# A change to a kernel

A Trainium2 kernel in raw Bass. Each change is traced through the code before it is run; then its result is given, and at the end why.

## The inputs

From the reference program:

~~~python
kernel_name = 'mk_dlrm_tower_d1_rec_r8_baf3f6'
~~~

The reference program's inputs, by name, type and shape:

~~~text
dense_ctx: float32 [512, 16]
ids: int32 [512, 39]
tbl_0: float32 [125000, 16]
tbl_1: float32 [1250, 16]
tbl_2: float32 [125000, 16]
tbl_3: float32 [125000, 16]
tbl_4: float32 [1000, 16]
tbl_5: float32 [1000, 16]
tbl_6: float32 [1000, 16]
tbl_7: float32 [12500, 16]
tbl_8: float32 [125000, 16]
tbl_9: float32 [125000, 16]
tbl_10: float32 [125000, 16]
tbl_11: float32 [1000, 16]
tbl_12: float32 [1250, 16]
tbl_13: float32 [12500, 16]
tbl_14: float32 [125000, 16]
tbl_15: float32 [125000, 16]
tbl_16: float32 [1000, 16]
tbl_17: float32 [1250, 16]
tbl_18: float32 [12500, 16]
tbl_19: float32 [1250, 16]
tbl_20: float32 [1250, 16]
tbl_21: float32 [1250, 16]
tbl_22: float32 [12500, 16]
tbl_23: float32 [125000, 16]
tbl_24: float32 [12500, 16]
tbl_25: float32 [12500, 16]
tbl_26: float32 [1000, 16]
tbl_27: float32 [1250, 16]
tbl_28: float32 [1000, 16]
tbl_29: float32 [12500, 16]
tbl_30: float32 [1000, 16]
tbl_31: float32 [1000, 16]
tbl_32: float32 [125000, 16]
tbl_33: float32 [125000, 16]
tbl_34: float32 [1000, 16]
tbl_35: float32 [1250, 16]
tbl_36: float32 [125000, 16]
tbl_37: float32 [12500, 16]
tbl_38: float32 [12500, 16]
W_top1: float32 [272, 512]
b_top1: float32 [512]
W_top2: float32 [512, 256]
b_top2: float32 [256]
W_top3: float32 [256, 1]
L0_rec_W0: float32 [128, 1521]
L0_rec_W1: float32 [128, 4992]
~~~

## The kernel

This version passes the check below. Parts that the changes do not touch are left out, as marked.

~~~python
from contextlib import ExitStack
import numpy as np
import concourse.bass as bass
from concourse import mybir
F32 = mybir.dt.float32
F32R = mybir.dt.float32r
I32 = mybir.dt.int32
ALU = mybir.AluOpType
ACT = mybir.ActivationFunctionType
P = 128
B, F, D, H = 512, 39, 16, 128
M1, M2, DENSE = 512, 256, 16
TILES = B // P
CB = 512 // D
COLS = P // CB
ALL = TILES * COLS
NG, GB = 4, 8
GF = F + 1
CHUNKS = 6
LEFT = F * (F + 1) // 2 - CHUNKS * P
STEPS = 4
SLOTS = COLS * STEPS
END = ALL * STEPS
SIZES = [125000, 1250, 125000, 125000, 1000, 1000, 1000, 12500, 125000, 125000, 125000, 1000, 1250, 12500,
         125000, 125000, 1000, 1250, 12500, 1250, 1250, 1250, 12500, 125000, 12500, 12500, 1000, 1250, 1000,
# ... lines 26 to 38 stand in the diff
LO = 64
ROWS = LO + F
# ... lines 41 to 53 stand in the diff
    return [p % 32 for p in range(96)] + [32 + (p % 7) for p in range(21)] + extra
def pair_tables():
    base = base_fields()
    want = [CHUNKS * base.count(v) + (v < LEFT) for v in range(F)]
    out = [{v} | {(v + s) % F for s in range(1, F // 2 + 1)} for v in range(F)]
    while True:
        over = [v for v in range(F) if len(out[v]) > want[v]]
# ... lines 61 to 83 left out
SPLIT_X_AT = {split_step(k): k for k in range(1, ALL)}
TURN_AT = {STEPS * (k + 1) + (1 if k + 2 <= LATE_COLS else 0): k for k in range(ALL)}
def t_uses():
    uses = [("base", 0)]
    for n in range(END + 1):
        if n in BASE_AT:
            uses.append(("base", BASE_AT[n]))
        if n in TURN_AT:
            uses.append(("xT", TURN_AT[n]))
    return uses
# ... lines 94 to 118 stand in the diff
        def sb(name, shape, dt=F32):
            return ctx.enter_context(nc.sbuf_tensor(name, shape, dt))
        def ps(name, shape):
# ... lines 122 to 139 stand in the diff
        ident_sb = sb("ident_sb", [P, P])
        base_sb = sb("base_sb", [P, 2, 512])
        prod = sb("prod", [P, STEPS, 2, 512])
        prod_hi = sb("prod_hi", [P, STEPS, 2, 512], F32R)
        prod_lo = sb("prod_lo", [P, LAST, 2, 512], F32R)
        w0_hi = sb("w0_hi", [P, CHUNKS + 1, H], F32R)
        w0_lo = sb("w0_lo", [P, CHUNKS, H], F32R)
        w1_sb = sb("w1_sb", [P, F, H])
        x1_sb = sb("x1_sb", [P, 2, 512])
        x1T_hi = sb("x1T_hi", [P, COLS, NG, H], F32R)
        x1T_lo = sb("x1T_lo", [P, COLS, NG, H], F32R)
        e_diag = [sb(f"e_diag{i}", [P, GB, NG, 2 * GF], F32R) for i in range(COLS)]
        gram_sb = sb("gram_sb", [P, GF, P])
        z1T = sb("z1T", [P, B])
        z2T = sb("z2T", [P, B])
        dense3_r = sb("dense3_r", [LROWS, B], F32R)
        wt1_sb = sb("wt1_sb", [P, 2, M1])
        wt1d3_r = sb("wt1d3_r", [LROWS, M1], F32R)
        wt2_sb = sb("wt2_sb", [P, M1 // P, M2])
# ... lines 159 to 179 stand in the diff
        dense3_sb, wt1d3_sb = z1T[0:LROWS, :], z2T[0:LROWS, :]
        wt1_hi, wt1_lo = prod_hi[:, 0, :, :], prod_lo[:, 0, :, :]
# ... lines 182 to 187 left out
        h1_lo = x1T_lo_flat[:, 0:4 * E].rearrange("p (k n) -> p k n", n=E)
# ... lines 189 to 194 left out
        sel_ps = [ps(f"sel_ps{i}", [P, 2, 512]) for i in range(2)]
        xt_pair = ps("xt_ps", [P, 2, 512])
        x1_ps, t_ps = xt_pair[:, 0, :], xt_pair[:, 1, :]
        gz_pair = ps("gz_ps", [P, 2, 512])
# ... lines 199 to 204 left out
        ids_in = sem("ids_in")
        index_ready = sem("index_ready")
        consts_in = sem("consts_in")
# ... lines 208 to 210 left out
        keys_in = sem("keys_in")
        small_a_in = sem("small_a_in")
        looked_up = [sem(f"looked_up{k}") for k in range(ALL)]
        small_stored = [sem(f"small_stored{t}") for t in range(TILES)]
        rows_stored = [sem(f"rows_stored{k}") for k in range(ALL)]
        x_in = [sem(f"x_in{i}") for i in range(BUFS)]
        x_small_in = [sem(f"x_small_in{i}") for i in range(BUFS)]
        rows_hi_done = sem("rows_hi_done")
        rows_lo_done = sem("rows_lo_done")
# ... lines 220 to 231 stand in the diff
        sel_ready = sem("sel_ready")
        w0_sum = sem("w0_sum")
# ... lines 234 to 236 left out
        emb_hi_done = sem("emb_hi_done")
        emb_lo_done = sem("emb_lo_done")
        emb_stored = sem("emb_stored")
# ... lines 240 to 248 left out
        diag_in = [sem(f"diag_in{i}") for i in range(COLS)]
# ... lines 250 to 270 left out
        y_out = sem("y_out")
        block = ctx.enter_context(nc.Block())
# ... lines 273 to 308 stand in the diff
                    sp.wait_ge(g_done, (t - 1) * SLOTS + NG * (c + 1))
                for k in range(GB):
# ... lines 311 to 383 stand in the diff
                return sel_r[0:ROWS, c * P:(c + 1) * P]
            def t_turn(use):
                if use != T_USES[0]:
                    pe.wait_ge(t_free, t_count(use) - 1)
            def base_rows(k):
# ... lines 389 to 392 left out
                nc.tensor.matmul(t_ps, selector(0), embT[:, k % 2, :], start=True, stop=True).then_inc(t_full, 1)
# ... lines 394 to 412 left out
            def main(n):
                k, s = divmod(n, STEPS)
                if n == 0:
                    pe.wait_ge(w0_ready, 1)
                if s == 0 and k > 0:
                    pe.wait_ge(x1_taken, k)
                pe.wait_ge(lo_done, n + 1)
                if s < LAST:
                    for a in range(2):
                        i = 2 * s + a
                        hi, lo = prod_hi[:, s, a, :], prod_lo[:, s, a, :]
                        nc.tensor.matmul(x1_ps, w0_hi[:, i, :], hi, start=(i == 0), stop=False)
                        nc.tensor.matmul(x1_ps, w0_hi[:, i, :], lo, start=False, stop=False)
                        mm = nc.tensor.matmul(x1_ps, w0_lo[:, i, :], hi, start=False, stop=False)
                else:
                    mm = nc.tensor.matmul(x1_ps, w0_hi[0:LROWS, CHUNKS, :], prod_hi[0:LROWS, s, 0, :],
                                          start=False, stop=True)
                mm.then_inc(main_done, 1)
            def gram(i):
                t, c, g = i // SLOTS, i // NG % COLS, i % NG
                if g == 0:
                    pe.wait_ge(t_free, t_count(("xT", i // NG)))
                    pe.wait_ge(diag_in[c], (t + 1) * 16 * GB)
                if i > 1:
                    pe.wait_ge(g_taken, i - 1)
                if t > 0 and (c, g) == (0, 1):
                    pe.wait_ge(z_taken, 2 * t)
                o = gz_ps[g % 2][:, 0:GB * GF].rearrange("p (b f) -> p b f", f=GF)
                e_hi, e_lo = e_diag[c][:, :, g, 0:GF], e_diag[c][:, :, g, GF:2 * GF]
                nc.tensor.matmul(o, x1T_hi[:, c, g, :], e_hi, start=True, stop=False)
                nc.tensor.matmul(o, x1T_hi[:, c, g, :], e_lo, start=False, stop=False)
                nc.tensor.matmul(o, x1T_lo[:, c, g, :], e_hi, start=False, stop=True).then_inc(g_done, 1)
            def layer2(t, j0, j1):
                if j0 == 0:
                    pe.wait_ge(g_taken, (t + 1) * SLOTS)
# ... lines 448 to 454 left out
            def tower1(m):
# ... lines 456 to 459 left out
                if m % 2 == 0:
                    pe.wait_ge(mult_done, END - 1 + m // 2)
                cols = slice(m * P, (m + 1) * P)
# ... lines 463 to 468 left out
            def tower2(m):
                if m == 0:
                    pe.wait_ge(wt_ready, 2)
                    pe.wait_ge(x1_taken, ALL)
                cols = slice(m * P, (m + 1) * P)
                for k in range(M1 // P):
                    pe.wait_ge(h1_lo_done, k + 1)
                    nc.tensor.matmul(h2_ps[m], wt2_hi[:, k, cols], h1_hi[:, k, :], start=(k == 0), stop=False)
                    nc.tensor.matmul(h2_ps[m], wt2_hi[:, k, cols], h1_lo[:, k, :], start=False, stop=False)
                    mm = nc.tensor.matmul(h2_ps[m], wt2_lo[:, k, cols], h1_hi[:, k, :], start=False,
                                          stop=(k == M1 // P - 1))
                mm.then_inc(h2_ps_done, 1)
            def eighth(pair, f):
# ... lines 482 to 506 stand in the diff
            def keep_busy(times, n):
                for _ in range(times):
                    nc.tensor.matmul(sel_ps[1][:, 0, 0:n], small_a[0:KEYS_A, 0:P], small_a[0:KEYS_A, 0:n],
# ... lines 510 to 523 stand in the diff
            for n in range(END):
                k, s = divmod(n, STEPS)
                if n in BASE_AT:
# ... lines 527 to 545 stand in the diff
                gram(i)
                if i % 2 == 1:
                    tower1(i // 2 - 28)
            layer2(TILES - 1, 0, F)
            pe.wait_ge(tower_in, 5 * 16)
            tower2(0)
            pe.wait_ge(z_taken, 2 * TILES)
            for m in range(M1 // P):
                o = h1_late_ps[:, m * P:(m + 1) * P]
                cols = slice(m * P, (m + 1) * P)
# ... lines 556 to 576 left out
        def _(act):
            def copy(o, i):
                return nc.scalar.activation(o, i, ACT.Copy)
            def split_x(k):
                if k >= 2:
                    act.wait_ge(sel_done, STEPS * (k - 1))
                if k < DIRECT:
                    act.wait_ge(looked_up[k], 16 * PER_COL)
                    if k > 0:
# ... lines 586 to 611 stand in the diff
                    act.wait_ge(mult_done, STEPS * (k - 1))
                copy(base_sb[:, k % 2, :], t_ps).then_inc(t_free, 1)
            def take_x1T(k):
                act.wait_ge(t_full, t_count(("xT", k)))
                copy(x1T_hi[:, k % COLS, :, :].rearrange("p n h -> p (n h)"), t_ps).then_inc(xT_hi_done, 1)
            def products_hi(n):
# ... lines 618 to 621 left out
                if s < LAST:
                    copy(prod_hi[:, s, :, :], prod[:, s, :, :]).then_inc(hi_done, 1)
                else:
                    copy(prod_hi[0:LROWS, s, 0, :], prod[0:LROWS, s, 0, :]).then_inc(hi_done, 1)
            def take_x1(k):
                act.wait_ge(main_done, STEPS * (k + 1))
                copy(x1_sb[:, k % 2, :], x1_ps).then_inc(x1_taken, 1)
            def take_gram(i):
                act.wait_ge(g_done, i + 1)
                if i % SLOTS == 0 and i > 0:
                    act.wait_ge(z_taken, 2 * (i // SLOTS))
                b0 = i % SLOTS * GB
                copy(gram_sb[:, :, b0:b0 + GB].rearrange("p j b -> p b j"),
                     gz_ps[i % 2][:, 0:GB * GF].rearrange("p (b j) -> p b j", b=GB)).then_inc(g_taken, 1)
            def dense_high():
                act.wait_ge(dense_in, 2 * 16)
                copy(dense3_r[:, :], dense3_sb)
                copy(wt1d3_r[:, :], wt1d3_sb).then_inc(dense_hi_done, 1)
            def relu(o, i, bias):
                return nc.scalar.activation(o, i, ACT.Relu, bias=bias)
            def z_high():
                act.wait_ge(z_taken, 2 * (TILES - 1))
                copy(z_hi[:, 0, :], z1T[:, 0:E])
                copy(z_hi[:, 1, :], z2T[:, 0:E]).then_inc(z_hi_done, 1)
            def weights_high(i):
                if i == 0:
                    act.wait_ge(tower_in, 5 * 16)
                act.wait_ge(main_done, END - 3 + i)
                copy([wt1_hi, wt2_hi][i], [wt1_sb, wt2_sb][i][:, :, :]).then_inc(wt_hi_done, 1)
            def take_h1(m):
                if m == 0:
                    act.wait_ge(main_done, END)
                    act.wait_ge(lo_done, END)
                act.wait_ge(h1_ps_done, m + 1)
                relu(h1[:, m, :], h1_ps[m], b1_sb[:, m:m + 1])
                relu(h1_hi[:, m, :], h1_ps[m], b1_sb[:, m:m + 1]).then_inc(h1_hi_done, 1)
            def zero_diag(i):
# ... lines 659 to 685 stand in the diff
                k, s = divmod(n, STEPS)
                if n + 1 < END:
# ... lines 688 to 690 left out
                if n > 0:
                    for i in grams(n - 1):
                        take_gram(i)
                if n in BASE_AT:
                    take_base(BASE_AT[n])
                if n - 1 in TURN_AT:
# ... lines 697 to 715 stand in the diff
            take_h1(1)
            take_h1(2)
# ... lines 718 to 731 left out
            copy(y_sb, y_ps).then_inc(y_done, 1)
        @block.vector
        def _(dve):
            def subtract(o, whole, hi):
                return nc.vector.tensor_tensor(o, whole, hi, ALU.subtract)
            def split_x(k):
                if k < DIRECT:
                    dve.wait_ge(rows_hi_done, k + 1)
# ... lines 740 to 761 stand in the diff
                if s == 0:
                    dve.wait_ge(t_free, t_count(("base", k)))
                if n >= STEPS:
                    dve.wait_ge(hi_done, n - STEPS + 1)
                if s < LAST:
                    base = base_sb[:, k % 2, :].unsqueeze(1).to_broadcast([P, 2, 512])
                    nc.vector.tensor_tensor(prod[:, s, :, :], sel_ps[s % 2][:, :, :], base,
                                            ALU.mult).then_inc(mult_done, 1)
                else:
                    nc.vector.tensor_tensor(prod[0:LROWS, s, 0, :], sel_ps[s % 2][0:LROWS, 0, :],
                                            base_sb[0:LROWS, k % 2, :], ALU.mult).then_inc(mult_done, 1)
# ... lines 773 to 783 left out
            def take_x1T(k):
                dve.wait_ge(xT_hi_done, k + 1)
                subtract(x1T_lo[:, k % COLS, :, :].rearrange("p n h -> p (n h)"), t_ps,
                         x1T_hi[:, k % COLS, :, :].rearrange("p n h -> p (n h)").bitcast(F32)).then_inc(t_free, 1)
            def take_z(t):
                dve.wait_ge(g_taken, (t + 1) * SLOTS)
                done = slice(t * P, (t + 1) * P)
                nc.vector.tensor_copy(z1T[:, done], gram_sb[:, F, :]).then_inc(z_taken, 1)
                dve.wait_ge(z_done, t + 1)
                nc.vector.tensor_copy(z2T[:, done], z_ps[:, 0:P]).then_inc(z_taken, 1)
# ... lines 794 to 798 left out
            def z_low():
                dve.wait_ge(z_hi_done, 1)
                subtract(z_lo[:, 0, :], z1T[:, 0:E], z_hi[:, 0, :].bitcast(F32))
                subtract(z_lo[:, 1, :], z2T[:, 0:E], z_hi[:, 1, :].bitcast(F32)).then_inc(z_ready, 1)
            def weights_low(i):
                dve.wait_ge(wt_hi_done, i + 1)
                subtract([wt1_lo, wt2_lo][i], [wt1_sb, wt2_sb][i][:, :, :],
                         [wt1_hi, wt2_hi][i].bitcast(F32)).then_inc(wt_ready, 1)
            def h1_low(m):
# ... lines 808 to 852 stand in the diff
            subtract(w0_lo[:, :, :].rearrange("p k h -> p (k h)"), w0a_sb[:, 0:n],
                     w0_hi[:, 0:CHUNKS, :].rearrange("p k h -> p (k h)").bitcast(F32))
            subtract(w0_hi[64:96, CHUNKS, :], w0a_sb[64:96, n:n + H],
# ... lines 856 to 860 left out
            for n in range(END):
                k, s = divmod(n, STEPS)
                if n + 2 < END:
                    multiply(n + 2)
                if n + 1 < END:
                    products_lo(n + 1)
                if n in SPLIT_X_AT:
# ... lines 868 to 882 stand in the diff
                    dense_low()
            weights_low(0)
            z_low()
            take_x1T(ALL - 1)
# ... lines 887 to 889 left out
            take_z(TILES - 1)
def kernel(**inputs):
# ... lines 892 to 895 left out
    sel = np.zeros((SEL_ROWS, CHUNKS + 2, P), np.float32)
    rows = np.arange(P)
# ... lines 898 to 905 left out
    w0a = np.zeros((P, CHUNKS + 1, H), w0.dtype)
    w0b = np.zeros((P, CHUNKS + 1, H), w0.dtype)
    for p, c, i, j in ([(p, c, base[p], partner[c][p]) for c in range(CHUNKS) for p in range(P)]
                       + [(p, CHUNKS, i, j) for p, i, j in left_rows]):
        w0a[p, c] = w0[:, i * F + j]
        if i != j:
            w0b[p, c] = w0[:, j * F + i]
    dense, wt1 = np.asarray(inputs["dense_ctx"]), np.asarray(inputs["W_top1"])
    dense3, wt1d3 = np.zeros((LROWS, B), dense.dtype), np.zeros((LROWS, M1), wt1.dtype)
    for r in (0, 32, 64):
        dense3[r:r + DENSE] = dense.T
# ... lines 917 to 937 stand in the diff
        "sel": sel.reshape(SEL_ROWS, -1),
        "ident": np.eye(P, dtype=np.float32),
        "w0a": w0a.reshape(P, -1),
        "w0b": w0b.reshape(P, -1),
        "w1": w1,
        "wt1": wt1,
        "wt1d3": wt1d3,
        "wt2": np.asarray(inputs["W_top2"]),
        "wt3": np.asarray(inputs["W_top3"]).reshape(M2 // P, P).T,
# ... lines 947 to 954 left out
    build(nc, out=out, **aps)
    r = run_bass_kernel_spmd(nc, [{f"{n}_dram": a for n, a in arrays.items()}], core_ids=[0])
    return r.results[0]["y_dram"].reshape(B, 1)
~~~

## The check

Each version is built for the chip and then run in the instruction-level simulator with its race detector on. The run must end, and the outputs must be finite and agree with the reference within bounds. A version can fail by a data race, a semaphore race, a deadlock, NaN or inf, wrong values, a read of memory that it has not written, or a refusal by the build. The simulator fills memory that was never written with NaN and refuses most reads of bytes that still belong to an earlier tile.

## Change 1, to the kernel above

~~~diff
--- before.py
+++ after.py
@@ -26,13 +26,14 @@
          12500, 1000, 1000, 125000, 125000, 1000, 1250, 125000, 12500, 12500]
 ROWS_A, SPAN_A = 1000, 8
 KEYS_A = ROWS_A // SPAN_A
-NS = 7
+NS = 8
 NL = F - NS
+WIDE = [NL + 1] + [NL] * (TILES - 1)
 FIELDS_A = [f for f in range(F) if SIZES[f] == ROWS_A][0:NS]
 ORDER = [f for f in range(F) if f not in FIELDS_A] + FIELDS_A
 WA = SPAN_A * D
-LOOKUPS = B * NL // P
-PER_COL = LOOKUPS // ALL
+LOOKUPS = sum(WIDE)
+PER_COL = WIDE[0] // COLS
 LAST = STEPS - 1
 E = B - P
 LROWS = 96
@@ -41,13 +42,14 @@
 SEL_ROWS = 112
 BUFS = 3
 DIRECT = BUFS
-PER = P // NL
+PER = P // WIDE[0]
 MARKS = 2 + SPAN_A + 1
-G_START = [14, 13, 12, 11]
-G_STEPS = [(0, 2), (2, 3), (3, 5), (5, 6), (6, 8), (8, 10), (10, 11), (11, 13), (13, 14), (14, 16)]
-G_LAST = [(0, 2), (2, 4), (4, 6), (6, 8), (8, 10)]
+PIECES = [(t, f) for t in range(TILES) for f in range(WIDE[t] - NL, NS)]
+G_START = [14, 14, 14, 12]
+G_SPREAD = [(0, 2), (2, 3), (3, 5), (5, 6), (6, 8), (8, 10), (10, 11), (11, 13), (13, 14), (14, 16)]
+G_DENSE = [(i, i + 2) for i in range(0, 16, 2)]
+G_STEPS = [G_SPREAD, G_SPREAD, G_DENSE, G_DENSE[0:4]]
 Z_STEPS = 5
-SPLIT_AT = 10
 LATE_COLS = 6
 def base_fields():
     extra = list(range(LEFT, LEFT + P - 3 * F))
@@ -94,25 +96,34 @@
 T_USES = t_uses()
 def t_count(use):
     return T_USES.index(use) + 1
+def lookups_of(k):
+    t, c = divmod(k, COLS)
+    first = sum(WIDE[0:t])
+    return first + c * PER_COL, first + min((c + 1) * PER_COL, WIDE[t])
+def rows_at(t):
+    return sum(WIDE[0:t]) * P * D
+SPLITS = {10: (0, 0, P), 26: (1, 0, P), 42: (2, 0, P), 54: (3, 0, P // 2), 58: (3, P // 2, P)}
+HOT_AT = {2: 2, 6: 3}
+def splits_done(t, p):
+    return list(SPLITS.values()).index((t, p, P if t < TILES - 1 or p > 0 else P // 2)) + 1
 def grams(n):
     for t in range(TILES):
         i = n - t * SLOTS - G_START[t]
-        pattern = G_STEPS if t < TILES - 1 else G_LAST
-        if 0 <= i < len(pattern):
-            return [t * SLOTS + g for g in range(*pattern[i])]
+        if 0 <= i < len(G_STEPS[t]):
+            return [t * SLOTS + g for g in range(*G_STEPS[t][i])]
     return []
 def layer2_at(n):
     for t in range(TILES - 1):
-        i = n - t * SLOTS - G_START[t] - len(G_STEPS)
+        i = n - t * SLOTS - G_START[t] - len(G_STEPS[t])
         if 0 <= i < Z_STEPS:
             return t, i * F // Z_STEPS, (i + 1) * F // Z_STEPS
     return None
 def z_tile(n):
     for t in range(TILES - 1):
-        if n == t * SLOTS + G_START[t] + len(G_STEPS) + Z_STEPS:
+        if n == t * SLOTS + G_START[t] + len(G_STEPS[t]) + Z_STEPS:
             return t
     return None
-def build(nc, small_ids, ids, first_rows, keys, tables_a, marks, dense3, sel, ident, w0a, w0b, w1, wt1, wt1d3, wt2, wt3, b1,
+def build(nc, small_ids, ids, keys, tables_a, marks, dense3, sel, ident, w0a, w0b, w1, wt1, wt1d3, wt2, wt3, b1,
           b2, tables, out):
     ctx = ExitStack()
     with ctx:
@@ -122,18 +133,17 @@
             return ctx.enter_context(nc.psum_tensor(name, shape, F32))
         def sem(name):
             return ctx.enter_context(nc.semaphore(name))
-        rows_dram = nc.dram_tensor("rows_dram", (B, NL, D), F32, kind="Internal")
+        rows_dram = nc.dram_tensor("rows_dram", (LOOKUPS, P, D), F32, kind="Internal")
         small_dram = nc.dram_tensor("small_dram", (B, NS, D), F32, kind="Internal")
         e_dram = nc.dram_tensor("e_dram", (B, D, 2 * GF), F32, kind="Internal")
-        ids_sb = sb("ids_sb", [P, LOOKUPS], I32)
-        first_sb = sb("first_sb", [P, 1], I32)
+        ids_sb = sb("ids_sb", [P, 2 * LOOKUPS], I32)
         index_sb = sb("index_sb", [P, LOOKUPS], I32)
         rows_sb = sb("rows_sb", [P, LOOKUPS, D])
         rows_hi = sb("rows_hi", [P, PER_COL, D], F32R)
         rows_lo = sb("rows_lo", [P, PER_COL, D], F32R)
         x_f = sb("x_f", [F, BUFS, 512])
         embT = sb("embT", [ROWS, 2, 512], F32R)
-        emb_rows = sb("emb_rows", [P, NL * D])
+        emb_rows = sb("emb_rows", [P, WIDE[0] * D])
         emb_small = sb("emb_small", [P, TILES, NS * D])
         emb_split = sb("emb_split", [P, D, 2 * GF])
         sel_r = sb("sel_r", [SEL_ROWS, (CHUNKS + 2) * P], F32R)
@@ -159,21 +169,22 @@
         wt3_sb = sb("wt3_sb", [P, M2 // P])
         b1_sb = sb("b1_sb", [P, M1 // P])
         b2_sb = sb("b2_sb", [P, M2 // P])
-        marks_sb = sb("marks_sb", [P, MARKS])
-        small_ids_sb = sb("small_ids_sb", [P, TILES * NS], I32)
-        place = sb("place", [P, TILES * NS], I32)
+        marks_sb = sb("marks_sb", [P, MARKS + NS])
+        small_ids_sb = sb("small_ids_sb", [P, len(PIECES)], I32)
+        place = sb("place", [P, len(PIECES)], I32)
         keys_sb = x1_sb[0:NS, 0, :].bitcast(I32)
-        keys_r, rows_r = embT[0:NS, 0, :], embT[0:NS, 1, 0:NS]
         gram_flat = gram_sb[:, :, :].rearrange("p j b -> p (j b)")
         y_sb = gram_flat[0:1, 0:B]
         small_a = gram_flat[:, 0:NS * WA]
         picked = gram_flat[:, NS * WA:2 * NS * WA]
-        mask_sb = gram_flat[:, 2 * NS * WA:2 * NS * WA + TILES * NS * SPAN_A].rearrange("p (f a) -> p f a", a=SPAN_A)
+        mask_sb = gram_flat[:, 2 * NS * WA:2 * NS * WA + len(PIECES) * SPAN_A].rearrange("p (f a) -> p f a", a=SPAN_A)
         x1T_hi_flat = x1T_hi[:, :, :, :].rearrange("p c n h -> p (c n h)")
         x1T_lo_flat = x1T_lo[:, :, :, :].rearrange("p c n h -> p (c n h)")
+        keys_r, pick_r = x1T_hi_flat[0:NS, 0:512], x1T_lo_flat[0:NS, 0:NS]
         prod_lo_flat = prod_lo[:, :, :, :].rearrange("p s a n -> p (s a n)")
-        hot = [prod_lo_flat[0:KEYS_A, i * NS * P:(i + 1) * NS * P] for i in range(3)] + [x1T_hi_flat[0:KEYS_A, 0:NS * P]]
-        apart = base_sb[0:KEYS_A, :, :].rearrange("p a n -> p (a n)")[:, 0:NS * P]
+        hot = [prod_lo_flat[0:KEYS_A, 0:NS * P], prod_lo_flat[0:KEYS_A, NS * P:2 * NS * P],
+               x1T_hi_flat[0:KEYS_A, 2 * 512:], x1T_hi_flat[0:KEYS_A, 2 * 512:]]
+        apart = x1T_lo_flat[0:KEYS_A, 2 * 512:]
         w0a_sb = prod[:, 0, :, :].rearrange("p a n -> p (a n)")[:, 0:(CHUNKS + 1) * H]
         w0b_sb = prod[:, 1, :, :].rearrange("p a n -> p (a n)")[:, 0:(CHUNKS + 1) * H]
         sel_sb = prod[0:SEL_ROWS, 2, :, :].rearrange("p a n -> p (a n)")
@@ -220,12 +231,12 @@
         x_hi_done = sem("x_hi_done")
         x_lo_done = sem("x_lo_done")
         emb_in = sem("emb_in")
-        rows_ready = sem("rows_ready")
+        pick_ready = sem("pick_ready")
         keys_ready = sem("keys_ready")
         spread_done = sem("spread_done")
-        hot_even_done = sem("hot_even_done")
+        hot_first_done = sem("hot_first_done")
+        hot_done = sem("hot_done")
         apart_done = sem("apart_done")
-        hot_odd_done = sem("hot_odd_done")
         found_done = sem("found_done")
         picked_done = sem("picked_done")
         small_done = sem("small_done")
@@ -273,36 +284,44 @@
         @block.sync
         def _(sp):
             def store_small(t):
+                first = WIDE[t] - NL
                 sp.wait_ge(small_done, t + 1)
-                sp.dma_start(small_dram[t * P:(t + 1) * P, :, :], emb_small[:, t, :].rearrange("p (f d) -> p f d", d=D)
-                             ).then_inc(small_stored[t], 16)
+                sp.dma_start(small_dram[t * P:(t + 1) * P, first:, :],
+                             emb_small[:, t, first * D:].rearrange("p (f d) -> p f d", d=D)).then_inc(small_stored[t], 16)
             def store_rows(k):
-                sp.wait_ge(looked_up[k], 16 * PER_COL)
-                sp.dma_start(bass.AP(rows_dram, k * CB * NL * D, [[D, P], [P * D, PER_COL], [1, D]]),
-                             rows_sb[:, k * PER_COL:(k + 1) * PER_COL, :]).then_inc(rows_stored[k], 16)
-            def load_x(k):
+                first, end = lookups_of(k)
+                sp.wait_ge(looked_up[k], 16 * (end - first))
+                sp.dma_start(rows_dram[first:end, :, :].rearrange("l p d -> p l d"), rows_sb[:, first:end, :]
+                             ).then_inc(rows_stored[k], 16)
+            def load_small(k):
                 t, cols = k // COLS, slice(k * CB, (k + 1) * CB)
                 if k >= BUFS:
                     sp.wait_ge(x_lo_done, k - BUFS + 1)
                 sp.wait_ge(small_stored[t], 16)
-                sp.dma_start(x_f[NL:F, k % BUFS, :].rearrange("f (s d) -> f s d", d=D),
-                             small_dram[cols, :, :].rearrange("s f d -> f s d")).then_inc(x_small_in[k % BUFS], 16)
-                if k >= DIRECT:
-                    sp.wait_ge(rows_stored[k], 16)
-                    sp.dma_start(x_f[0:NL, k % BUFS, :].rearrange("f (s d) -> f s d", d=D),
-                                 rows_dram[cols, :, :].rearrange("s f d -> f s d")).then_inc(x_in[k % BUFS], 16)
-            def load_emb(t):
-                for k in range(t * COLS, (t + 1) * COLS):
+                sp.dma_start(x_f[WIDE[t]:F, k % BUFS, :].rearrange("f (s d) -> f s d", d=D),
+                             small_dram[cols, WIDE[t] - NL:, :].rearrange("s f d -> f s d")
+                             ).then_inc(x_small_in[k % BUFS], 16)
+            def load_x(k):
+                t, c = divmod(k, COLS)
+                n = WIDE[t]
+                sp.wait_ge(rows_stored[k], 16)
+                for f0, f1 in ((0, 16), (16, n)):
+                    rows = bass.AP(rows_dram, rows_at(t) + (c * CB * n + f0) * D, [[D, f1 - f0], [n * D, CB], [1, D]])
+                    sp.dma_start(x_f[f0:f1, k % BUFS, :].rearrange("f (s d) -> f s d", d=D), rows
+                                 ).then_inc(x_in[k % BUFS], 16)
+            def load_emb(t, p0, p1):
+                n = WIDE[t]
+                for k in range(t * COLS + p0 // CB, t * COLS + p1 // CB):
                     sp.wait_ge(rows_stored[k], 16)
                 if t > 0:
                     sp.wait_ge(emb_lo_done, 2 * t)
-                sp.dma_start(emb_rows[:, :], rows_dram[t * P:(t + 1) * P, :, :].rearrange("s f d -> s (f d)")
-                             ).then_inc(emb_in, 16)
-            def store_emb(t):
-                sp.wait_ge(emb_lo_done, 2 * (t + 1))
-                sp.dma_start(e_dram[t * P:(t + 1) * P, :, :], emb_split[:, :, :]).then_inc(emb_stored, 16)
+                rows = bass.AP(rows_dram, rows_at(t) + p0 * n * D, [[n * D, p1 - p0], [1, n * D]])
+                sp.dma_start(emb_rows[p0:p1, 0:n * D], rows).then_inc(emb_in, 16)
+            def store_emb(t, p0, p1):
+                sp.wait_ge(emb_lo_done, 2 * splits_done(t, p0))
+                sp.dma_start(e_dram[t * P + p0:t * P + p1, :, :], emb_split[p0:p1, :, :]).then_inc(emb_stored, 16)
             def diagonals(t, c):
-                sp.wait_ge(emb_stored, 16 * (t + 1))
+                sp.wait_ge(emb_stored, 16 * splits_done(t, c * CB // (P // 2) * (P // 2) if t == TILES - 1 else 0))
                 if t == 0:
                     sp.wait_ge(diag_zero, c + 1)
                 else:
@@ -311,73 +330,79 @@
                     rows = e_dram[t * P + c * CB:t * P + (c + 1) * CB, :, :].rearrange("(g k) d f -> k d g f", k=GB)
                     sp.dma_start(e_diag[c][k * D:(k + 1) * D, k, :, :].bitcast(F32), rows[k, :, :, :]
                                  ).then_inc(diag_in[c], 16)
+            def bring(k):
+                store_rows(k)
+                load_small(k)
+                load_x(k)
             def load_w1(i):
                 sp.dma_start(w1_sb[:, i * 13:(i + 1) * 13, :], w1[:, i * 13:(i + 1) * 13, :]).then_inc(w1_in, 16)
             sp.dma_start(ids_sb[:, :], ids).then_inc(ids_in, 16)
-            sp.dma_start(first_sb[:, :], first_rows).then_inc(ids_in, 16)
             sp.dma_start(keys_sb, keys).then_inc(keys_in, 16)
             sp.dma_start(marks_sb[:, :], marks).then_inc(keys_in, 16)
+            sp.dma_start(small_a, tables_a).then_inc(small_a_in, 16)
             sp.dma_start(small_ids_sb[:, :], small_ids).then_inc(keys_in, 16)
-            sp.dma_start(ident_sb[:, :], ident).then_inc(keys_in, 16)
-            sp.dma_start(small_a, tables_a).then_inc(small_a_in, 16)
             sp.dma_start(w0a_sb, w0a).then_inc(consts_in, 16)
             sp.dma_start(w0b_sb, w0b).then_inc(consts_in, 16)
             sp.dma_start(sel_sb, sel).then_inc(consts_in, 16)
+            sp.dma_start(ident_sb[:, :], ident).then_inc(consts_in, 16)
             store_small(0)
-            load_x(0)
+            load_small(0)
             store_small(1)
-            store_small(2)
+            store_rows(0)
+            load_small(1)
             sp.dma_start(dense3_sb, dense3).then_inc(dense_in, 16)
             sp.dma_start(wt1d3_sb, wt1d3).then_inc(dense_in, 16)
-            store_rows(0)
+            load_small(2)
             load_w1(0)
-            load_x(1)
             store_rows(1)
             load_w1(1)
-            store_small(3)
-            load_x(2)
             store_rows(2)
             load_w1(2)
-            store_rows(3)
-            load_x(3)
-            load_emb(0)
-            store_rows(4)
-            load_x(4)
+            store_small(2)
+            bring(3)
+            load_emb(0, 0, P)
             sp.dma_start(wt1_sb[:, :, :], wt1[0:2 * P, :].rearrange("(k p) n -> p k n", p=P)).then_inc(tower_in, 16)
             sp.dma_start(wt2_sb[:, :, :], wt2.rearrange("(k p) n -> p k n", p=P)).then_inc(tower_in, 16)
             sp.dma_start(wt3_sb[:, :], wt3).then_inc(tower_in, 16)
             sp.dma_start(b1_sb[:, :], b1).then_inc(tower_in, 16)
             sp.dma_start(b2_sb[:, :], b2).then_inc(tower_in, 16)
-            for t in range(TILES):
+            store_small(3)
+            for t in range(TILES - 1):
                 k = COLS * (t + 1)
-                store_emb(t)
+                if t > 0:
+                    bring(k)
+                store_emb(t, 0, P)
+                if t == 0:
+                    bring(k)
                 diagonals(t, 0)
                 diagonals(t, 1)
-                if t < TILES - 1:
-                    store_rows(k + 1)
-                    load_x(k + 1)
+                bring(k + 1)
+                if t == TILES - 2:
+                    load_emb(t + 1, 0, P // 2)
                 diagonals(t, 2)
                 diagonals(t, 3)
-                if t < TILES - 1:
-                    store_rows(k + 2)
-                    load_x(k + 2)
-                    store_rows(k + 3)
-                    load_x(k + 3)
-                    load_emb(t + 1)
-                if t < TILES - 2:
-                    store_rows(k + 4)
-                    load_x(k + 4)
+                bring(k + 2)
+                bring(k + 3)
+                if t == TILES - 2:
+                    store_emb(t + 1, 0, P // 2)
+                    diagonals(t + 1, 0)
+                load_emb(t + 1, P // 2 if t == TILES - 2 else 0, P)
+            diagonals(TILES - 1, 1)
+            store_emb(TILES - 1, P // 2, P)
+            diagonals(TILES - 1, 2)
+            diagonals(TILES - 1, 3)
             sp.wait_ge(y_done, 1)
             sp.dma_start(out, y_sb).then_inc(y_out, 16)
             sp.wait_ge(y_out, 16)
         @block.gpsimd
         def _(pool):
             pool.wait_ge(index_ready, 1)
-            for i in range(LOOKUPS):
-                pool.indirect_dma_start(
-                    rows_sb[:, i, :], None, tables,
-                    bass.IndirectOffsetOnAxis(ap=index_sb[:, i:i + 1], axis=0),
-                ).then_inc(looked_up[i // PER_COL], 16)
+            for k in range(ALL):
+                for i in range(*lookups_of(k)):
+                    pool.indirect_dma_start(
+                        rows_sb[:, i, :], None, tables,
+                        bass.IndirectOffsetOnAxis(ap=index_sb[:, i:i + 1], axis=0),
+                    ).then_inc(looked_up[k], 16)
         @block.tensor
         def _(pe):
             def selector(c):
@@ -482,25 +507,22 @@
                 return pair[:, f // 4, f % 4 * P:(f % 4 + 1) * P]
             def spread(t, pair):
                 if t == 0:
-                    pe.wait_ge(rows_ready, 1)
+                    pe.wait_ge(pick_ready, 1)
                     pe.wait_ge(keys_ready, 3)
-                elif t == 3:
-                    pe.wait_ge(apart_done, 1)
-                for f in range(NS):
-                    row = rows_r[:, f:f + 1].to_broadcast([NS, KEYS_A])
+                elif t > 1:
+                    pe.wait_ge(picked_done, t if t == 3 else 1)
+                for f in range(WIDE[t] - NL, NS):
+                    row = pick_r[:, f:f + 1].to_broadcast([NS, KEYS_A])
                     mm = nc.tensor.matmul(eighth(pair, f)[0:KEYS_A, :], row, keys_r[:, t * P:(t + 1) * P],
                                           start=True, stop=True)
                 mm.then_inc(spread_done, 1)
             def find(t, pair):
-                if t % 2 == 0:
-                    pe.wait_ge(hot_even_done, t // 2 + 1)
+                if t == 0:
+                    pe.wait_ge(hot_first_done, 1)
+                    pe.wait_ge(small_a_in, 16)
                 else:
-                    pe.wait_ge(hot_odd_done, t // 2 + 1)
-                if t == 0:
-                    pe.wait_ge(small_a_in, 16)
-                elif t == 3:
-                    pe.wait_ge(picked_done, 1)
-                for f in range(NS):
+                    pe.wait_ge(hot_done, t)
+                for f in range(WIDE[t] - NL, NS):
                     mm = nc.tensor.matmul(eighth(pair, f), hot[t][:, f * P:(f + 1) * P].bitcast(F32),
                                           small_a[0:KEYS_A, f * WA:(f + 1) * WA], start=True, stop=True)
                 mm.then_inc(found_done, 1)
@@ -510,14 +532,10 @@
                                      start=True, stop=True)
             spread(0, sel_ps[0])
             spread(1, sel_ps[1])
-            spread(2, xt_pair)
             find(0, gz_pair)
             find(1, sel_ps[0])
-            find(2, xt_pair)
-            spread(3, sel_ps[1])
-            find(3, gz_pair)
-            keep_busy(2, 512)
-            pe.wait_ge(picked_done, 3)
+            keep_busy(3, 512)
+            pe.wait_ge(picked_done, 2)
             base_rows(0)
             for n in range(3):
                 partners(n)
@@ -527,19 +545,22 @@
                     base_rows(BASE_AT[n])
                 if n + 3 < END:
                     partners(n + 3)
-                if s > 0:
-                    main(n)
+                main(n)
+                if n + 1 in HOT_AT:
+                    spread(HOT_AT[n + 1], gz_pair)
+                if n - 1 in HOT_AT:
+                    find(HOT_AT[n - 1], gz_pair)
                 for i in grams(n):
                     gram(i)
                 if layer2_at(n):
                     layer2(*layer2_at(n))
-                if s == 0:
-                    main(n)
                 if n in TURN_AT:
                     transpose_x1(TURN_AT[n])
-            for i in range(58, 60):
-                gram(i)
+            gram(56)
+            gram(57)
             transpose_x1(ALL - 1)
+            gram(58)
+            gram(59)
             tower1(0)
             tower1(1)
             for i in range(60, 64):
@@ -586,26 +607,25 @@
                         act.wait_ge(rows_lo_done, k)
                     copy(rows_hi[:, :, :], rows_sb[:, k * PER_COL:(k + 1) * PER_COL, :]).then_inc(rows_hi_done, 1)
                     act.wait_ge(rows_hi_done, k + 1)
-                    to = embT[0:NL, k % 2, :].rearrange("f (l j d) -> f l j d", j=PER, d=D)
+                    to = embT[0:WIDE[0], k % 2, :].rearrange("f (l j d) -> f l j d", j=PER, d=D)
                     for j in range(PER):
-                        copy(to[:, :, j, :], rows_hi[j * NL:(j + 1) * NL, :, :].bitcast(F32))
+                        copy(to[:, :, j, :], rows_hi[j * WIDE[0]:(j + 1) * WIDE[0], :, :].bitcast(F32))
                     act.wait_ge(x_small_in[k % BUFS], 16 * (k // BUFS + 1))
-                    copy(embT[NL:F, k % 2, :], x_f[NL:F, k % BUFS, :]).then_inc(x_hi_done, 1)
+                    copy(embT[WIDE[0]:F, k % 2, :], x_f[WIDE[0]:F, k % BUFS, :]).then_inc(x_hi_done, 1)
                 else:
                     act.wait_ge(x_small_in[k % BUFS], 16 * (k // BUFS + 1))
-                    act.wait_ge(x_in[k % BUFS], 16 * (k // BUFS))
+                    act.wait_ge(x_in[k % BUFS], 2 * 16 * (k // BUFS))
                     copy(embT[0:F, k % 2, :], x_f[:, k % BUFS, :]).then_inc(x_hi_done, 1)
-            def split_emb(t, p):
-                if p == 0:
-                    act.wait_ge(emb_in, 16 * (t + 1))
-                    if t > 0:
-                        act.wait_ge(emb_stored, 16 * t)
-                    copy(emb_split[:, :, 0:NL].bitcast(F32R), emb_rows[:, :].rearrange("p (f d) -> p d f", d=D)
-                         ).then_inc(emb_hi_done, 1)
-                else:
-                    act.wait_ge(small_done, t + 1)
-                    copy(emb_split[:, :, NL:F].bitcast(F32R), emb_small[:, t, :].rearrange("p (f d) -> p d f", d=D)
-                         ).then_inc(emb_hi_done, 1)
+            def split_emb(t, p0, p1):
+                n, rows = WIDE[t], slice(p0, p1)
+                act.wait_ge(emb_in, 16 * splits_done(t, p0))
+                if t > 0:
+                    act.wait_ge(emb_stored, 16 * t)
+                copy(emb_split[rows, :, 0:n].bitcast(F32R), emb_rows[rows, 0:n * D].rearrange("p (f d) -> p d f", d=D)
+                     ).then_inc(emb_hi_done, 1)
+                act.wait_ge(small_done, t + 1)
+                copy(emb_split[rows, :, n:F].bitcast(F32R),
+                     emb_small[rows, t, (n - NL) * D:].rearrange("p (f d) -> p d f", d=D)).then_inc(emb_hi_done, 1)
             def take_base(k):
                 act.wait_ge(t_full, t_count(("base", k)))
                 if k >= 2:
@@ -659,27 +679,25 @@
                 nc.scalar.activation(e_diag[i][:, :, :, :].rearrange("p b g f -> p (b g f)"),
                                      marks_sb[:, 2:3].to_broadcast([P, NG * GB * 2 * GF]), ACT.Copy,
                                      scale=0.0).then_inc(diag_zero, 1)
-            def hot_odd(t, pair):
+            def hot_act(t, pair):
                 act.wait_ge(spread_done, t + 1)
                 if t > 1:
-                    act.wait_ge(hot_odd_done, t // 2)
-                found = pair[0:KEYS_A, :, :].rearrange("k a n -> k (a n)")[:, 0:NS * P]
+                    act.wait_ge(found_done, t)
+                found = pair[0:KEYS_A, :, :].rearrange("k a n -> k (a n)")
                 nc.scalar.activation(apart, found, ACT.Abs, bias=marks_sb[0:KEYS_A, 0:1]).then_inc(apart_done, 1)
-                act.wait_ge(apart_done, t // 2 + 1)
-                nc.scalar.activation(hot[t], apart, ACT.Relu, scale=-1.0,
-                                     bias=marks_sb[0:KEYS_A, MARKS - 1:MARKS]).then_inc(hot_odd_done, 1)
-            act.wait_ge(keys_in, 4 * 16)
-            copy(rows_r, ident_sb[0:NS, 0:NS]).then_inc(rows_ready, 1)
+                act.wait_ge(apart_done, t)
+                nc.scalar.activation(hot[t], apart.bitcast(F32), ACT.Relu, scale=-1.0,
+                                     bias=marks_sb[0:KEYS_A, MARKS - 1:MARKS]).then_inc(hot_done, 1)
+            act.wait_ge(keys_in, 3 * 16)
+            copy(pick_r, marks_sb[0:NS, MARKS:]).then_inc(pick_ready, 1)
             nc.scalar.activation(embT[32:LO, :, :], marks_sb[32:LO, 2:3].unsqueeze(2).to_broadcast([LO - 32, 2, 512]),
                                  ACT.Copy, scale=0.0)
-            hot_odd(1, sel_ps[1])
-            hot_odd(3, sel_ps[1])
-            act.wait_ge(consts_in, 3 * 16)
+            hot_act(1, sel_ps[1])
+            act.wait_ge(consts_in, 4 * 16)
             copy(sel_r[:, :], sel_sb).then_inc(sel_ready, 1)
             act.wait_ge(w0_sum, 1)
             copy(w0_hi[:, :, :].rearrange("p k h -> p (k h)"), w0a_sb).then_inc(w0_hi_done, 1)
             split_x(0)
-            zero_diag(0)
             take_base(0)
             products_hi(0)
             for n in range(END):
@@ -697,19 +715,22 @@
                     take_x1T(TURN_AT[n - 1])
                 if s == LAST:
                     take_x1(k)
-                if n % SLOTS == SPLIT_AT:
-                    split_emb(n // SLOTS, 0)
-                    split_emb(n // SLOTS, 1)
-                if n < 3:
-                    zero_diag(n + 1)
+                if n in HOT_AT:
+                    hot_act(HOT_AT[n], gz_pair)
+                if n in SPLITS:
+                    split_emb(*SPLITS[n])
+                if n in (3, 5, 7, 9):
+                    zero_diag((n - 3) // 2)
                 if n == 4:
                     dense_high()
                 if n == END - 2:
                     weights_high(0)
                     z_high()
-            for i in grams(END - 1) + [58, 59]:
+            for i in grams(END - 1) + [56, 57]:
                 take_gram(i)
             take_x1T(ALL - 1)
+            take_gram(58)
+            take_gram(59)
             take_h1(0)
             for i in range(60, 64):
                 take_gram(i)
@@ -740,22 +761,25 @@
                     subtract(rows_lo[:, :, :], rows_sb[:, k * PER_COL:(k + 1) * PER_COL, :], rows_hi[:, :, :].bitcast(F32)
                              ).then_inc(rows_lo_done, 1)
                     dve.wait_ge(rows_lo_done, k + 1)
-                    to = embT[LO:LO + NL, k % 2, :].rearrange("f (l j d) -> f l j d", j=PER, d=D)
+                    to = embT[LO:LO + WIDE[0], k % 2, :].rearrange("f (l j d) -> f l j d", j=PER, d=D)
                     for j in range(PER):
-                        nc.vector.tensor_copy(to[:, :, j, :], rows_lo[j * NL:(j + 1) * NL, :, :].bitcast(F32))
+                        nc.vector.tensor_copy(to[:, :, j, :], rows_lo[j * WIDE[0]:(j + 1) * WIDE[0], :, :].bitcast(F32))
                     dve.wait_ge(x_hi_done, k + 1)
-                    subtract(embT[LO + NL:ROWS, k % 2, :], x_f[NL:F, k % BUFS, :], embT[NL:F, k % 2, :].bitcast(F32)
+                    subtract(embT[LO + WIDE[0]:ROWS, k % 2, :], x_f[WIDE[0]:F, k % BUFS, :], embT[WIDE[0]:F, k % 2, :].bitcast(F32)
                              ).then_inc(x_lo_done, 1)
                 else:
                     dve.wait_ge(x_hi_done, k + 1)
                     subtract(embT[LO:ROWS, k % 2, :], x_f[:, k % BUFS, :], embT[0:F, k % 2, :].bitcast(F32)
                              ).then_inc(x_lo_done, 1)
-            def split_emb(t, p):
-                first, end = ((0, NL), (NL, F))[p]
-                whole = emb_rows[:, :] if p == 0 else emb_small[:, t, :]
-                dve.wait_ge(emb_hi_done, 2 * t + p + 1)
-                subtract(emb_split[:, :, GF + first:GF + end], whole.rearrange("p (f d) -> p d f", d=D),
-                         emb_split[:, :, first:end]).then_inc(emb_lo_done, 1)
+            def split_emb(t, p0, p1):
+                n, rows, done = WIDE[t], slice(p0, p1), 2 * splits_done(t, p0)
+                dve.wait_ge(emb_hi_done, done - 1)
+                subtract(emb_split[rows, :, GF:GF + n], emb_rows[rows, 0:n * D].rearrange("p (f d) -> p d f", d=D),
+                         emb_split[rows, :, 0:n]).then_inc(emb_lo_done, 1)
+                dve.wait_ge(emb_hi_done, done)
+                subtract(emb_split[rows, :, GF + n:GF + F],
+                         emb_small[rows, t, (n - NL) * D:].rearrange("p (f d) -> p d f", d=D),
+                         emb_split[rows, :, n:F]).then_inc(emb_lo_done, 1)
             def multiply(n):
                 k, s = divmod(n, STEPS)
                 dve.wait_ge(sel_done, n + 1)
@@ -808,45 +832,47 @@
                 dve.wait_ge(h1_hi_done, m + 1)
                 subtract(h1_lo[:, m, :], h1[:, m, :], h1_hi[:, m, :].bitcast(F32)).then_inc(h1_lo_done, 1)
             def index():
-                dve.wait_ge(ids_in, 2 * 16)
-                nc.vector.tensor_tensor(index_sb[:, :], ids_sb[:, :], first_sb[:, :].to_broadcast([P, LOOKUPS]),
+                dve.wait_ge(ids_in, 16)
+                nc.vector.tensor_tensor(index_sb[:, :], ids_sb[:, 0:LOOKUPS], ids_sb[:, LOOKUPS:],
                                         ALU.add).then_inc(index_ready, 1)
             def keys_and_masks():
-                dve.wait_ge(keys_in, 4 * 16)
+                dve.wait_ge(keys_in, 3 * 16)
                 nc.vector.tensor_scalar(keys_sb, keys_sb, -SPAN_A, None, ALU.bitwise_and).then_inc(keys_ready, 1)
                 nc.vector.tensor_scalar(place[:, :], small_ids_sb[:, :], SPAN_A - 1, None, ALU.bitwise_and
                                         ).then_inc(keys_ready, 1)
                 dve.wait_ge(keys_ready, 2)
                 nc.vector.tensor_copy(keys_r, keys_sb).then_inc(keys_ready, 1)
-                a = place[:, :].unsqueeze(2).to_broadcast([P, TILES * NS, SPAN_A])
-                b = marks_sb[:, 2:2 + SPAN_A].unsqueeze(1).to_broadcast([P, TILES * NS, SPAN_A])
+                a = place[:, :].unsqueeze(2).to_broadcast([P, len(PIECES), SPAN_A])
+                b = marks_sb[:, 2:2 + SPAN_A].unsqueeze(1).to_broadcast([P, len(PIECES), SPAN_A])
                 nc.vector.tensor_tensor(mask_sb, a, b, ALU.is_equal).then_inc(keys_ready, 1)
-            def hot_even(t, pair):
-                dve.wait_ge(spread_done, t + 1)
-                nc.vector.tensor_scalar(hot[t], pair[0:KEYS_A, :, :].rearrange("k a n -> k (a n)")[:, 0:NS * P],
-                                        marks_sb[0:KEYS_A, 1:2], None, ALU.is_equal).then_inc(hot_even_done, 1)
+            def hot_first(pair):
+                first = (WIDE[0] - NL) * P
+                dve.wait_ge(spread_done, 1)
+                nc.vector.tensor_scalar(hot[0][:, first:], pair[0:KEYS_A, :, :].rearrange("k a n -> k (a n)")[:, first:],
+                                        marks_sb[0:KEYS_A, 1:2], None, ALU.is_equal).then_inc(hot_first_done, 1)
             def pick(t, pair):
                 dve.wait_ge(found_done, t + 1)
                 dve.wait_ge(keys_ready, 4)
                 if t > 0:
                     dve.wait_ge(small_done, t)
-                found = pair[:, :, :].rearrange("p a n -> p (a n)")[:, 0:NS * WA]
-                masks = mask_sb[:, t * NS:(t + 1) * NS, :].unsqueeze(2).to_broadcast([P, NS, D, SPAN_A])
-                nc.vector.tensor_tensor(picked.rearrange("p (f d a) -> p f d a", d=D, a=SPAN_A),
+                first, end = WIDE[t] - NL, NS
+                m, n = PIECES.index((t, first)), end - first
+                found = pair[:, :, :].rearrange("p a n -> p (a n)")[:, first * WA:]
+                keep = picked[:, 0:n * WA]
+                masks = mask_sb[:, m:m + n, :].unsqueeze(2).to_broadcast([P, n, D, SPAN_A])
+                nc.vector.tensor_tensor(keep.rearrange("p (f d a) -> p f d a", d=D, a=SPAN_A),
                                         found.rearrange("p (f d a) -> p f d a", d=D, a=SPAN_A), masks, ALU.mult
                                         ).then_inc(picked_done, 1)
                 dve.wait_ge(picked_done, t + 1)
-                nc.vector.tensor_reduce(emb_small[:, t, :], picked.rearrange("p (f a) -> p f a", a=SPAN_A),
+                nc.vector.tensor_reduce(emb_small[:, t, first * D:], keep.rearrange("p (f a) -> p f a", a=SPAN_A),
                                         mybir.AxisListType.X, ALU.add).then_inc(small_done, 1)
             index()
             keys_and_masks()
-            hot_even(0, sel_ps[0])
-            hot_even(2, xt_pair)
+            hot_first(sel_ps[0])
             pick(0, gz_pair)
+            dve.wait_ge(consts_in, 4 * 16)
+            nc.vector.tensor_tensor(w0a_sb, w0a_sb, w0b_sb, ALU.add).then_inc(w0_sum, 1)
             pick(1, sel_ps[0])
-            dve.wait_ge(consts_in, 3 * 16)
-            nc.vector.tensor_tensor(w0a_sb, w0a_sb, w0b_sb, ALU.add).then_inc(w0_sum, 1)
-            pick(2, xt_pair)
             split_x(0)
             dve.wait_ge(w0_hi_done, 1)
             n = CHUNKS * H
@@ -868,15 +894,15 @@
                     split_x(SPLIT_X_AT[n])
                 if n - 1 in TURN_AT:
                     take_x1T(TURN_AT[n - 1])
+                if n - 2 in HOT_AT:
+                    pick(HOT_AT[n - 2], gz_pair)
                 if n == 1:
-                    pick(3, gz_pair)
                     nc.vector.tensor_copy(emb_split[:, :, F:GF],
                                           marks_sb[:, MARKS - 1:MARKS].unsqueeze(1).to_broadcast([P, D, 1]))
                     nc.vector.tensor_copy(emb_split[:, :, GF + F:],
                                           marks_sb[:, 2:3].unsqueeze(1).to_broadcast([P, D, 1]))
-                if n % SLOTS == SPLIT_AT:
-                    split_emb(n // SLOTS, 0)
-                    split_emb(n // SLOTS, 1)
+                if n in SPLITS:
+                    split_emb(*SPLITS[n])
                 if z_tile(n) is not None:
                     take_z(z_tile(n))
                 if n == 5:
@@ -917,21 +943,25 @@
         wt1d3[r:r + DENSE] = wt1[2 * P:]
     w1 = np.asarray(inputs["L0_rec_W1"]).reshape(H, H, F)[:, :, ORDER].transpose(1, 2, 0)
     ids = np.asarray(inputs["ids"])[:, ORDER]
-    wide, small = ids[:, 0:NL], ids[:, NL:]
-    per = P // NL
-    first = np.cumsum([0] + [SIZES[f] for f in ORDER[0:NL - 1]])
+    first = np.cumsum([0] + [SIZES[f] for f in ORDER[0:WIDE[0] - 1]]).astype(ids.dtype)
+    at, plus, small_ids = [], [], []
+    for t, n in enumerate(WIDE):
+        rows = ids[t * P:(t + 1) * P]
+        at.append(rows[:, 0:n].reshape(n, P).T)
+        plus.append(np.tile(first[0:n], (P, 1)).reshape(n, P).T)
+        small_ids.append(rows[:, n:])
     tables_a = np.zeros((P, NS, D, SPAN_A), np.float32)
     for i, f in enumerate(FIELDS_A):
         tables_a[0:KEYS_A, i] = np.asarray(inputs[f"tbl_{f}"]).reshape(KEYS_A, SPAN_A, D).transpose(0, 2, 1)
-    marks = np.zeros((P, MARKS), np.float32)
+    marks = np.zeros((P, MARKS + NS), np.float32)
     marks[:, 0], marks[:, 1], marks[:, 2:2 + SPAN_A] = -SPAN_A * np.arange(P), SPAN_A * np.arange(P), np.arange(SPAN_A)
     marks[:, MARKS - 1] = 1
+    marks[0:NS, MARKS:] = np.eye(NS)
     arrays = {
-        "small_ids": small.reshape(TILES, P, NS).transpose(1, 0, 2).reshape(P, -1),
-        "ids": wide.reshape(LOOKUPS, per, NL).transpose(1, 2, 0).reshape(P, LOOKUPS),
-        "first_rows": np.tile(first, per).reshape(P, 1).astype(ids.dtype),
-        "keys": small.T,
-        "tables": np.concatenate([np.asarray(inputs[f"tbl_{f}"]) for f in ORDER[0:NL]]),
+        "small_ids": np.concatenate(small_ids, axis=1),
+        "ids": np.concatenate(at + plus, axis=1),
+        "keys": ids[:, NL:].T,
+        "tables": np.concatenate([np.asarray(inputs[f"tbl_{f}"]) for f in ORDER[0:WIDE[0]]]),
         "tables_a": tables_a.reshape(P, -1),
         "marks": marks,
         "dense3": dense3,
~~~

### Trace

1. Hunks in order.
   - Constants: `NS`=8, `NL`=31, `WIDE`=[32,31,31,31], `LOOKUPS`=125, `PER_COL`=8, `PIECES` has 31 entries. New gram timing, `SPLITS`, `HOT_AT`.
   - Tensors: `rows_dram` is (125,P,D). `ids_sb` is doubled. `keys_r`, `pick_r`, `hot[2]` and `apart` move into x1T_hi/lo, and `hot[3]` moves within x1T_hi. `marks_sb` grows by 8 columns.
   - Semaphores: `pick_ready`, `hot_first_done`, `hot_done`.
   - SP: `load_small`/`load_x` separate, half-tile `load_emb`/`store_emb`, new issue order.
   - Pool: lookups grouped by column.
   - PE: spreads and finds for tiles 2 and 3 move into the loop on `gz_pair`; `main` comes before grams; the tail is reordered.
   - ACT and DVE: matching `hot_act`, `pick`, `split_emb`, `zero_diag` moves. Host: new id arrays.

2. Host indices. There are ten fields of size 1000, so eight can be chosen. `rows[:, 0:n].reshape(n, P).T` puts flat lookup sample*n+field at [p,l] with l*128+p. `plus` has the same layout; `first` has 32 entries and `tables` holds 32 fields. The offset sum stays below 2^24, so the DVE int add is exact. Small pieces are 7+8+8+8=31, matching `PIECES`. Keys, `tables_a` and `eighth(pair, f)` use f in 0..7, and tile 0 skips f=0 in spread, find, `hot_first`, `pick`, `store_small` and `load_small`. The layouts agree.

3. Do column loads read rows not yet stored? Tile 1, c=1 needs flat lookups 992..1983, while `lookups_of(5)` covers 1024..2047. Lookups 992..1023 belong to column 4. SP has already executed `wait_ge(rows_stored[4], 16)` in `load_x(4)`, and columns 4 to 15 are brought in order. At c=3 the rows are 24..30, that is 7 lookups, and `16 * (end - first)` = 112 fits. The upper end 3968 is exactly 31*128. Closed.

4. `x_in`: two DMAs per column, ACT waits `2 * 16 * (k // BUFS)`: k=3 needs 32, k=6 needs 64, k=15 needs 160. The next use is issued behind `x_lo_done`, so no mixed count. Direct columns are all tile 0 with width 32; partition starts are 0/32/64/96, and the DVE subtract has both SBUF inputs at 32.

5. Half-tile splits. `splits_done` gives 1,2,3,4,5. `load_emb(3,0,64)` waits rows of columns 12 and 13 (needs 1984 of 2048 lookups) and `emb_lo_done` ≥6. ACT waits `emb_in` ≥64; the fifth load is issued only after `store_emb(3,0,64)` passed `emb_lo_done` ≥8, so it cannot fill that count. ACT's write of partitions 64..127 needs only `emb_stored` ≥48, and the fourth store reads partitions 0..63, disjoint. `diagonals(3,0)` and `(3,1)` wait 64 before the fifth store is issued; `(3,2)` and `(3,3)` wait 80. Closed.

6. Is `keys_r` (x1T_hi column 0) overwritten before `spread(3)`? PE issues `spread(3, gz_pair)` at n=5, before `transpose_x1(0)` at n=5 (TURN 4+1). ACT `take_x1T(0)` runs at n=6 behind `t_full`. The Trainium skill's TensorE page says matmuls complete in program order, so `t_full` covers the spread. `pick_r` is in x1T_lo column 0, overwritten by DVE behind `xT_hi_done`. `hot[3]` and `apart` use columns 2 and 3, whose first turn is n=13, after `find(3)` at n=7. Closed.

7. `gz_pair` sequence. `find(0)`, `pick(0)`; `spread(2)` waits `picked_done` ≥1; `find(2)` waits `hot_done` ≥2; `spread(3)` waits `picked_done` ≥3; `find(3)` waits `hot_done` ≥3. `hot_act(3)` waits `found_done` ≥3 before overwriting the shared `hot[2]` region. `gram(0)` at n=14 follows `main(14)`, which waits `lo_done` ≥15, later on DVE than `pick(3)` at n=8. `find(1)` into `sel_ps[0]` follows the `hot_first_done` wait in `find(0)`. The same chain covers `picked` and `mask_sb` before `take_gram(0)`.

8. Values of `apart` as F32R: integer differences below 1024, keys multiples of 8, so Relu(1-x) yields 0 or 1. Exact enough.

9. Does the loop placement deadlock? ACT n=2 `hot_act(2)` needs PE n=1; PE n=3 `find(2)` needs it; DVE `pick(2)` at n=4; PE n=5 `spread(3)` needs `picked_done` 3; ACT n=6; PE n=7; DVE n=8. PE `main(5)` needs `lo_done` 6, issued in DVE n=4 before the pick. No cycle.

10. SP order: `store_small(2)` needs DVE n=4 before `bring(3)`; `store_small(3)` needs DVE n=8; `store_emb(0)` needs the split at n=10, and `bring(4)` now follows it. If `split_x(4)` stood at step 10 or earlier, DVE would wait for a load behind its own later split. `split_step` is left out. Column 4's first partner matmul is issued at PE n=13, so a later step fits; nothing printed shows the cycle.

11. Grams. Tile 2 runs n=46..53; `gram(44)` at n=52 needs turn 11 at n=48. Layer 2 runs 54..58, `take_z(2)` at 59, and `gram(49)` at n=60 waits `z_taken` ≥6. Tile 3: `gram(48)` needs `diagonals(3,0)`, fed by the split at 54; `gram(52)` at n=62 needs turn 13 at 56. Tail: 56, 57, transpose 15, 58, 59 on PE matches ACT's takes, with `g_taken` needed 55, 56, 57, 58. h1 data lands in x1T only after `tower1`, behind gram 59. Column 15 reuses slot 3, whose grams 44..47 are complete.

12. `ident` moved to `consts_in`; ACT waits 4*16 before `sel_ready`, which precedes any transpose. `diag_zero` at n=3..9 precedes the stores at n=10. `main` ahead of grams at s=0 needs only `x1_taken`, which ACT raises at n-1.

13. SBUF: large buffers sum to 208,668 B and small ones about 356 B, near 209,024 of about 212,800, plus small padding; growth is about 592 B. It fits.

14. Forecast: no printed line gives a fault. The riskiest new access is `keys_r` under x1T_hi column 0, closed by `act.wait_ge(t_full, t_count(("xT", k)))`. The remaining doubt is the hang of step 10 through the unprinted `split_step`. A pass is expected.

Verdict before the run: it passes the check (chance of passing: 77 in 100).

### Result

The version passed the check.

## Why change 1 passed

A near version failed with a semaphore race:

~~~text
SemaphoreRace: Activation (I-2113) increments semaphore 158:hot_done from 1 to 2 and is not ordered after PE (I-791)'s wait for it >= 1, which can be met by DVE (I-2717) (incremented it to 1) and also by this update: on hardware the wait may pass after either.
~~~

From that version to this one:

~~~diff
--- before.py
+++ after.py
@@ -235,4 +235,5 @@
         keys_ready = sem("keys_ready")
         spread_done = sem("spread_done")
+        hot_first_done = sem("hot_first_done")
         hot_done = sem("hot_done")
         apart_done = sem("apart_done")
@@ -369,6 +370,9 @@
             for t in range(TILES - 1):
                 k = COLS * (t + 1)
+                if t > 0:
+                    bring(k)
                 store_emb(t, 0, P)
-                bring(k)
+                if t == 0:
+                    bring(k)
                 diagonals(t, 0)
                 diagonals(t, 1)
@@ -379,8 +383,8 @@
                 diagonals(t, 3)
                 bring(k + 2)
+                bring(k + 3)
                 if t == TILES - 2:
                     store_emb(t + 1, 0, P // 2)
                     diagonals(t + 1, 0)
-                bring(k + 3)
                 load_emb(t + 1, P // 2 if t == TILES - 2 else 0, P)
             diagonals(TILES - 1, 1)
@@ -514,7 +518,9 @@
                 mm.then_inc(spread_done, 1)
             def find(t, pair):
-                pe.wait_ge(hot_done, t + 1)
                 if t == 0:
+                    pe.wait_ge(hot_first_done, 1)
                     pe.wait_ge(small_a_in, 16)
+                else:
+                    pe.wait_ge(hot_done, t)
                 for f in range(WIDE[t] - NL, NS):
                     mm = nc.tensor.matmul(eighth(pair, f), hot[t][:, f * P:(f + 1) * P].bitcast(F32),
@@ -844,5 +850,5 @@
                 dve.wait_ge(spread_done, 1)
                 nc.vector.tensor_scalar(hot[0][:, first:], pair[0:KEYS_A, :, :].rearrange("k a n -> k (a n)")[:, first:],
-                                        marks_sb[0:KEYS_A, 1:2], None, ALU.is_equal).then_inc(hot_done, 1)
+                                        marks_sb[0:KEYS_A, 1:2], None, ALU.is_equal).then_inc(hot_first_done, 1)
             def pick(t, pair):
                 dve.wait_ge(found_done, t + 1)
~~~

The place most easily broken is `find(0)`, which must not read `hot[0]` before DVE's `hot_first` has written it. Here PE waits `pe.wait_ge(hot_first_done, 1)`, and only `hot_first` increments that semaphore.

In the near version `hot_first` incremented `hot_done`, and `find` waited `pe.wait_ge(hot_done, t + 1)`. ACT's `hot_act(1)` increments the same semaphore. It needs `spread_done` at 2, not `find(0)`, so nothing orders it after PE's wait for 1 or after DVE's increment. The message names this pair: PE's wait >= 1, DVE's increment, and "also by this update" from Activation. If ACT came first, `find(0)` could read `hot[0]` too early (not run).

Now `hot_done` has one producer, ACT. `find(1)` waits for 1, and `hot_act(2)` first waits `found_done` at 2, so its increment follows `find(1)`. `hot_act(3)` waits `found_done` at 3, so its increment follows `find(2)`.

The deciding rule comes from the message: a wait must not be satisfiable by an increment that it did not count and that is ordered neither after the wait nor after the increments it counted. The code shows who increments.

On a chip. No chip run of this version is shown, and a pass in the simulator leaves that open.

The trace in hindsight. The forecast was right. Step 7 comes nearest: it lists the `hot_done` thresholds 2 and 3 and `hot_first_done`, and the one `found_done` wait it names, at 3 in `hot_act(3)`, orders ACT's last increment after `find(2)`; it does not name the wait at 2 in `hot_act(2)`. It never asks which engines increment `hot_done`, so the real risk was closed only in part.

Step 12 is false in "needs only `x1_taken`": `main` also has `pe.wait_ge(lo_done, n + 1)`, for example 17 at n=16.

Step 10 rested on the left-out `split_step`. The pass settles its hang doubt for the simulator. The 592-byte growth and the 209,024-byte total in step 13 recount correctly.

To carry over. When a change redistributes one-hot building between DVE and ACT, list every engine that increments each completion semaphore, and check that each increment which could meet a wait is either the intended one or ordered after that wait or after the increments that the wait counts.
